# A change to a kernel

A Trainium2 kernel in Tile. Each change is traced through the code before it is run; then its result is given, and at the end why.

## The inputs

From the reference program:

~~~python
kernel_name = 'mk_conv_seq_d1_conv_nhwc128_f3ea0d'
~~~

The reference program's inputs, by name, type and shape:

~~~text
x: float32 [2, 256, 128, 128]
L0_conv_ln_t_w: float32 [128]
L0_conv_ln_t_b: float32 [128]
L0_conv_t_wi: float32 [384, 128]
L0_conv_t_bi: float32 [384]
L0_conv_t_wo: float32 [128, 128]
L0_conv_t_bo: float32 [128]
L0_conv_ln_f_w: float32 [128]
L0_conv_ln_f_b: float32 [128]
L0_conv_f_wi: float32 [384, 128]
L0_conv_f_bi: float32 [384]
L0_conv_f_wo: float32 [128, 128]
L0_conv_f_bo: float32 [128]
L0_conv_ln_n_w: float32 [128]
L0_conv_ln_n_b: float32 [128]
L0_conv_w1: float32 [512, 128]
L0_conv_b1: float32 [512]
L0_conv_w2: float32 [128, 512]
L0_conv_b2: float32 [128]
~~~

## The kernel

This version passes the check below. Parts that the changes do not touch are left out, as marked.

~~~python
import math
from contextlib import ExitStack
from functools import partial
import concourse.bass as bass
import concourse.tile as tile
from concourse import mybir
from concourse.masks import make_identity
from concourse._compat import with_exitstack
F32 = mybir.dt.float32
BF16 = mybir.dt.bfloat16
I32 = mybir.dt.int32
AF = mybir.ActivationFunctionType
ALU = mybir.AluOpType
AX = mybir.AxisListType
PSUM = bass.MemoryType.PSUM
DRAM = bass.MemoryType.DRAM
P = 128
H = 4
D = 32
BAND = 16
EPS = 1e-5
NEG = -1e38
NT = 4
GA = 8
GB = 16
RUN = 32
TURNED = 4
SAFE = 30.0
LIMIT = 60.0
BANK = 512
HALF = P // 2
LARGE = 1e20
EXP_SET = "natural_log_exp_and_others"
class Consts:
    pass
def load_constants(ctx, tc, x, t_wiT, t_woT, f_wiT, f_woT, w1T, w2T, cols, rows):
    nc = tc.nc
    B, T, FB, C = x.shape
    k = Consts()
    k.NI = w1T.shape[1] // P
    const = ctx.enter_context(tc.tile_pool(name="const", bufs=1))
    k.const = const
    sync, scalar = InOrder(tc, nc.sync), InOrder(tc, nc.scalar)
    k.x0 = const.tile([P, NT, NT, C], F32, name="x0")
    def tokens(g, n, queues):
        for i in range(NT):
            f = i // (T // P) * NT + g
            queues[i % 2].dma_start(k.x0[rows_of(i), :, g : g + n], BoundedPath.of_times(x[0], i, slice(f, f + n)))
    def weight(src, n, name, queue=sync):
        t = const.tile([P, n], F32, name=name)
        queue.dma_start(t, src)
        return t
    def rows_in(a, b):
        for i in range(a, b):
            sync.dma_start(k.rows[:, i, :], rows[i : i + 1, :].partition_broadcast(P).squeeze(1))
    def late_weights():
        k.w2T = const.tile([P, k.NI, C], F32, name="w2T_sb")
        sync.dma_start(k.w2T, w2T.rearrange("(j p) c -> p j c", p=P))
    tokens(0, 1, (sync, scalar))
    k.cols = const.tile([P, 16], F32, name="cols_sb")
# ... lines 61 to 66 left out
    k.rows = const.tile([P, 3, C], F32, name="rows_sb")
# ... lines 68 to 72 left out
    k.ones = const.tile([P, P], F32, name="ones")
    nc.vector.memset(k.ones, 1.0)
    k.ident = const.tile([P, P], F32, name="ident")
    make_identity(nc, k.ident)
    k.mhalf = const.tile([P, NT], F32, name="mhalf")
    nc.vector.memset(k.mhalf, -0.5)
    dram = ctx.enter_context(tc.tile_pool(name="dram", bufs=1, space=DRAM))
    k.x1 = [dram.tile([T, FB, C], F32, name=f"x1_{b}") for b in range(B)]
    return k
def shifted_path(tc, k, x, out):
    nc = tc.nc
    B, T, FB, C = x.shape
    NI = k.NI
    NC_T = T // P
    scale = 1.0 / math.sqrt(D)
    with ExitStack() as ctx:
        gconst = ctx.enter_context(tc.tile_pool(name="gconst", bufs=1))
        xpool = ctx.enter_context(tc.tile_pool(name="gx", bufs=3))
        work = ctx.enter_context(tc.tile_pool(name="gwork", bufs=3))
        small = ctx.enter_context(tc.tile_pool(name="gsmall", bufs=6))
        ps_s = ctx.enter_context(tc.tile_pool(name="gps_s", bufs=2, space=PSUM))
        ps = ctx.enter_context(tc.tile_pool(name="gps", bufs=4, space=PSUM))
        ident_b = gconst.tile([P, P], BF16, name="ident_b")
        nc.vector.tensor_copy(ident_b, k.ident)
        mask_t = gconst.tile([P, 3, P], BF16, name="mask_t")
# ... lines 98 to 103 left out
        mask_f = gconst.tile([P, NT, P], BF16, name="mask_f")
# ... lines 105 to 111 left out
        for i in (2, 7):
            t = gconst.tile([P, 1], F32, name=f"bqs{i}")
            nc.vector.tensor_scalar_mul(t, k.cols[:, i : i + 1], scale)
            bqs.append(t)
        def col(i):
            return k.cols[:, i : i + 1]
        def norm_transposed(src, w_col, b_col):
            stats = small.tile([P, NT, 6], F32, name="stats")
            mv = small.tile([P, NT, 2], F32, name="mv")
# ... lines 121 to 123 left out
            rstd = small.tile([P, NT], F32, name="rstd")
            nc.gpsimd.tensor_scalar(rstd, mv[:, :, 1], EPS, None, ALU.add)
            nc.gpsimd.tensor_tensor(rstd, rstd, k.mhalf, ALU.pow)
            xh = work.tile([P, NT, C], F32, name="xh")
            xp = ps.tile([P, NT * P], F32, name="xp", tag="ps")
# ... lines 129 to 133 left out
            xnT = work.tile([P, NT * P], F32, name="xnT")
            nc.scalar.activation(xnT, xp, AF.Identity, bias=col(b_col), scale=col(w_col))
            return xnT
        def attention(src, dst, which, banks, mask, exp_after):
# ... lines 138 to 140 left out
            qp = ps.tile([P, NT * P], F32, name="qp", tag="ps")
            nc.tensor.matmul(qp, wi[:, 0:C], xnT, start=True, stop=True)
            qT = work.tile([P, NT * P], F32, name="qT")
            nc.scalar.activation(qT, qp, AF.Identity, bias=bqs[which], scale=scale)
            kp = ps.tile([P, NT * P], F32, name="kp", tag="ps")
            nc.tensor.matmul(kp, wi[:, C : 2 * C], xnT, start=True, stop=True)
            kT = work.tile([P, NT * P], F32, name="kT")
            nc.scalar.activation(kT, kp, AF.Identity, bias=col(c0 + 3), scale=1.0)
            vp = ps.tile([P, NT, C], F32, name="vp", tag="ps")
# ... lines 150 to 153 left out
            v = work.tile([P, NT, C], F32, name="v")
            nc.vector.tensor_copy(v, vp)
            pT = {}
            for bi, (rows_, _) in enumerate(banks):
                nb = sum(len(ks) for _, _, ks in rows_)
                nr = len(rows_)
                for hp in range(H // 2):
                    sp = ps_s.tile([P, 2, 512], F32, name="sp")
# ... lines 162 to 175 left out
                    nmax = small.tile([P, 2, nr], F32, name="nmax")
# ... lines 177 to 187 left out
                    p = work.tile([P, 2, nb * P], F32, name="p", tag="p")
                    rsum = small.tile([P, 2, nr], F32, name="rsum")
# ... lines 190 to 214 left out
                    for j in range(2):
                        tp = ps.tile([P, 512], F32, name="tp", tag="ps")
# ... lines 217 to 220 left out
                        t = work.tile([P, nb * P], F32, name="pT", tag="pT", bufs=6)
# ... lines 222 to 226 left out
            op = ps.tile([P, NT * P], F32, name="op", tag="ps")
            for bi, (_, cols_) in enumerate(banks):
                for c, (ki, n, m, qi) in enumerate(cols_):
                    first = c == 0 or qi >= cols_[c - 1][3] + cols_[c - 1][2]
                    last = c == len(cols_) - 1 or cols_[c + 1][3] >= qi + m
                    for h in range(H):
                        r = slice(h * D, (h + 1) * D)
                        nc.tensor.matmul(
                            op[r, qi * P : (qi + m) * P], v[:, ki, r], pT[bi, h][:, n * P : (n + m) * P],
                            start=first, stop=last,
                        )
            oT = work.tile([P, NT * P], F32, name="oT")
            nc.scalar.activation(oT, op, AF.Identity, bias=col(c0 + 4), scale=1.0)
            yp = ps.tile([P, NT, C], F32, name="yp", tag="ps")
# ... lines 241 to 245 left out
        def order_act(ins, after):
            if after is not None:
                tc.add_manual_dep(
                    ins.ins, after.name,
                    mybir.DependencyInfo(mybir.DependencyClass.NoSync, mybir.DependencyReason.DATA),
                    reason="activation tables",
                )
# ... lines 253 to 257 left out
        for b in range(B):
            xv = x[b].rearrange("(o p) f c -> p o f c", p=P)
            x1v = k.x1[b].rearrange("(o p) f c -> p o f c", p=P)
            for f0 in range(0, FB, GA):
                xt = xpool.tile([P, GA, NC_T, C], F32, name="xt", tag="x")
                for o in range(NC_T):
                    nc.sync.dma_start(xt[:, :, o, :], xv[:, o, f0 : f0 + GA, :])
                for g in range(0, GA, seq_per):
                    cur = xt[:, g : g + seq_per].rearrange("p f o c -> p (f o) c")
                    rd = work.tile([P, NT, C], F32, name="rd")
# ... lines 268 to 277 left out
        for b in range(B):
            x1v = k.x1[b].rearrange("t f c -> f t c")
            outv = out[b].rearrange("t f c -> f t c")
            for t0 in range(0, T, GB):
                xt = xpool.tile([P, GB, C], F32, name="xb", tag="x")
                nc.sync.dma_start(xt, x1v[:, t0 : t0 + GB, :])
                x2 = xpool.tile([P, GB, C], F32, name="x2", tag="x2", bufs=2)
# ... lines 285 to 293 left out
                for g in range(0, GB, NT):
                    cur = x2[:, g : g + NT, :]
                    xnT = norm_transposed(lambda i: cur[:, i, :], 10, 11)
                    hT = work.tile([P, NI, NT * P], F32, name="hT", bufs=2)
                    for j in range(NI):
                        hp_ = ps.tile([P, NT * P], F32, name="hp", tag="ps")
# ... lines 300 to 303 left out
                    res = work.tile([P, NT, C], F32, name="res")
# ... lines 305 to 307 left out
                    zp = ps.tile([P, NT, C], F32, name="zp", tag="ps")
# ... lines 309 to 316 left out
def by_rows(t):
    return t.rearrange("p (t i q) -> p i t q", i=NT, q=D)
def by_tile(t):
    return t.rearrange("p (i t q) -> p i t q", i=NT, q=D)
class Group:
    four = None
    def __init__(self, path, src, dst, before=None, store=None):
        self.path, self.src, self.dst = path, src, dst
        self.before, self.store = before, store
    def load(self):
        if self.before is not None:
            self.before()
    def bias(self):
        pass
    def statistics(self):
        path, vector = self.path, self.path.vector
        self.mv = self.means()
        stats = path.small.tile([P, NT, 6], F32, name="stats")
        for i in range(NT):
            vector.bn_stats(stats[:, i, :], self.src()[:, i, :])
        for i in range(NT):
            vector.bn_aggr(self.mv[:, i, :], stats[:, i, :])
    def means(self):
        if self.four is None:
            return self.path.small.tile([P, NT, 2], F32, name="mv", bufs=16)
        if self is self.four.groups[0]:
            self.four.mv = self.path.small.tile([P, NT * NT, 2], F32, name="mvs", bufs=3)
        return self.four.part(self.four.mv, self)
    def root(self):
        path, gpsimd = self.path, self.path.gpsimd
        self.rstd = path.small.tile([P, NT], F32, name="rstd", bufs=16)
        gpsimd.tensor_scalar(self.rstd, self.mv[:, :, 1], EPS, None, ALU.add)
        gpsimd.tensor_tensor(self.rstd, self.rstd, path.k.mhalf, ALU.pow)
    def root_by_scalar(self, to=None):
        path, n = self.path, self.mv.shape[1]
        ln = path.small.tile([P, n], F32, name=f"lnv{n}")
        path.scalar.activation(ln, self.mv[:, :, 1], AF.Ln, bias=path.eps)
        self.root0 = path.small.tile([P, n], F32, name="root0") if to is None else to
        path.scalar.activation(self.root0, ln, AF.Exp, scale=-0.5)
    def root_in_spare(self):
        path = self.path
        self.root_by_scalar(path.ps[path.banks["b2"]][:, BANK - self.mv.shape[1] :])
    def root_in_bank(self):
        path = self.path
        self.root_by_scalar(path.ps[path.banks["b2"]][:, 0 : self.mv.shape[1]])
    def refine(self):
        path, vector, y, n = self.path, self.path.vector, self.root0, self.mv.shape[1]
        t = path.small.tile([P, n], F32, name=f"vy{n}")
        vector.scalar_tensor_tensor(t, self.mv[:, :, 1], EPS, y, ALU.add, ALU.mult)
        vector.scalar_tensor_tensor(t, t, -0.5, y, ALU.mult, ALU.mult)
        self.rstd = path.small.tile([P, n], F32, name="rstd" if n == NT else "rstds", bufs=16 if n == NT else 3)
        vector.scalar_tensor_tensor(self.rstd, t, 1.5, y, ALU.add, ALU.mult)
    def normalize(self):
# ... lines 370 to 372 left out
        xh = path.work.tile([P, NT * run], F32, name="xh", bufs=2)
# ... lines 374 to 381 left out
    def turn(self):
        path = self.path
        z = path.work.tile([P, H, P], F32, name="z", bufs=2)
        path.vector.transpose(
            z.rearrange("p c (t q) -> p c t q", q=D), self.xh
        )
        self.turned = path.dram.tile([H, D, NT, P], F32, name="turned")
        for i in range(NT):
            path.sync.dma_start(self.turned[:, :, i, :].rearrange("c a x -> a c x"), z[rows_of(i)])
    def fetch(self):
        path = self.path
        self.xnT = path.work.tile([P, NT * P], F32, name="xnT")
        path.sync.dma_start(self.xnT, self.turned.rearrange("c a i x -> (c a) (i x)"))
    def normalize_flat(self):
        path = self.path
        self.xh = path.work.tile([P, NT, P], F32, name="xh", bufs=2)
        for i in range(NT):
            path.vector.tensor_scalar(
                self.xh[:, i], self.src()[:, i], self.mv[:, i, 0:1], self.rstd[:, i : i + 1], ALU.subtract, ALU.mult
            )
    def turn_by_tensor(self, bank, engine):
        path = self.path
        self.turned = path.bank([P, NT, NT, D], "turn", bank)
        for i in range(NT):
            path.tensor.matmul(
                self.turned[:, i].rearrange("p i q -> p (i q)"), self.xh[:, i], path.k.ident, start=True, stop=True
            )
        self.xnT = path.work.tile([P, NT * P], F32, name="xnT")
        to = self.xnT.rearrange("p (i t q) -> p t i q", i=NT, q=D)
        (engine.copy if engine is path.scalar else engine.tensor_copy)(to, self.turned)
    def first_half(self):
        pass
    def first_function(self):
        pass
    def first_mask(self):
        pass
    def second_half(self):
        pass
    def second_function(self):
        pass
    def second_mask(self):
        pass
    def queries_keys(self):
        pass
    def take_query(self):
        pass
    def take_key(self):
        pass
    def values(self):
        pass
    def take_values(self):
        pass
    def weigh(self):
        pass
    def invert(self):
        pass
    def divide(self):
        pass
    def output(self):
        pass
    def finish(self):
        pass
class Four(Group):
    def __init__(self, path, groups):
        self.path, self.groups = path, groups
        for group in groups:
            group.four = self
    def part(self, tile, group):
        i = self.groups.index(group) * NT
        return tile[:, i : i + NT]
    def refine(self):
        super().refine()
        for group in self.groups:
            group.rstd = self.part(self.rstd, group)
class Attention(Group):
# ... lines 457 to 459 left out
    def bias(self):
        self.path.gpsimd.tensor_tensor(
            self.dst(), self.src(), self.path.k.orow[self.which].unsqueeze(1).to_broadcast([P, NT, P]), ALU.add
        )
    def queries_keys(self):
        path = self.path
        wf = path.k.wf[self.which]
        self.qp = path.bank([P, NT * P], "qp", self.place.get("qp", path.held.pop("qp", None)))
        product(path, self.qp, wf[:, 0:P], self.xnT)
        self.kp = path.bank([P, NT * P], "kp", self.place.get("kp"))
        product(path, self.kp, wf[:, P : 2 * P], self.xnT)
    def take_query(self):
        path = self.path
        self.qT = path.work.tile([P, NT * P], F32, name="qT")
        path.scalar.activation(self.qT, self.qp, AF.Identity, bias=path.k.bq[self.which], scale=1.0)
    def take_key(self):
        path = self.path
        self.kT = path.work.tile([P, NT * P], F32, name="kT")
        path.scalar.copy(self.kT, self.kp)
    def values(self):
        path = self.path
        wv = path.k.wf[self.which][:, 2 * P : 3 * P]
        self.vp = path.bank([P, NT, P], "vp", self.place.get("vp"))
        for i in range(NT):
            product(path, self.vp[:, i], self.xnT[:, i * P : (i + 1) * P], wv, turn=2 if i in self.swapped else 0)
    def take_values(self):
        path = self.path
        self.v = path.work.tile([P, NT, P], F32, name="v", bufs=4)
        path.scalar.copy(self.v, self.vp)
    def invert(self):
        path = self.path
        ln = path.work.tile([P, NT * P], F32, name="ln", bufs=2)
        path.scalar.activation(ln, self.rp, AF.Ln)
        self.r0 = path.work.tile([P, NT * P], F32, name="r0", bufs=2)
        path.scalar.activation(self.r0, ln, AF.Exp, scale=-1.0)
    def invert_exactly(self):
        self.r0 = None
        self.r = self.path.work.tile([P, NT * P], F32, name="ln", bufs=2)
        self.path.vector.reciprocal(self.r, self.rp)
    def divide(self):
        path, vector = self.path, self.path.vector
        if self.r0 is None:
            self.oT = path.work.tile([P, NT * P], F32, name="oT", bufs=2)
            u = path.work.tile([P, NT * P], F32, name="u", bufs=2)
# ... lines 504 to 507 left out
        u = path.work.tile([P, NT * P], F32, name="u", bufs=2)
        vector.scalar_tensor_tensor(u, self.rp, 2.0, self.r0, ALU.subtract, ALU.mult)
        self.oT = path.work.tile([P, NT * P], F32, name="oT", bufs=2)
        vector.tensor_tensor(by_rows(self.oT), by_tile(self.op), by_tile(u), ALU.mult)
    def output(self):
        path = self.path
        self.yp = path.bank([P, NT, P], "yp", self.place.get("yp", path.held.pop("yp", None)))
        for i in range(NT):
            product(path, self.yp[:, i], self.oT[:, i * P : (i + 1) * P], path.k.wn[self.which])
    def finish(self):
        self.path.vector.tensor_tensor(self.dst(), self.yp, self.dst(), ALU.add)
        if self.store is not None:
            self.store()
def rows_of(h):
    return slice(h * D, (h + 1) * D)
def product(path, out, weights, x, start=True, stop=True, turn=0):
    for c in range(P // D):
        path.tensor.matmul(out[rows_of(c)], weights[:, rows_of((c + turn) % NT)], x, start=start, stop=stop)
class OverTime(Attention):
# ... lines 527 to 529 left out
    def values(self):
        path = self.path
        wv = path.k.wf[self.which][:, 2 * P : 3 * P]
        self.vp = [path.bank([P, 2, P], "vp", self.place.get(f"vp{s}")) for s in range(2)]
        for i in range(NT):
            product(
                path, self.vp[i // 2][:, i % 2], self.xnT[:, i * P : (i + 1) * P], wv, turn=2 if i in self.swapped else 0
            )
    def take_values(self):
        path = self.path
        self.v = path.work.tile([P, NT, P], F32, name="v", bufs=4)
        for s in range(2):
            path.scalar.copy(self.v[:, 2 * s : 2 * s + 2], self.vp[s])
    def first_tiles(self):
        path = self.path
        self.p0 = path.work.tile([P, 2, H, 2 * P], F32, name="p0", tag="p", bufs=3)
        self.s0 = {h: path.bank([P, 2, 2 * P], "sp", path.banks[f"a{h}"]) for h in range(H)}
    def second_tiles(self):
        path = self.path
        self.p1 = path.work.tile([P, 2, H, 2, P], F32, name="p1", tag="h", bufs=2)
        self.s1 = {h: path.bank([P, 2, P], "sp", path.banks[f"b{h}"]) for h in range(H)}
    def first_scores(self, h, s, e):
        r, a = rows_of(h), 2 * s * P
        self.path.tensor.matmul(
            self.s0[h][e : e + HALF, s, e:], self.kT[r, a + e : a + e + HALF], self.qT[r, a + e : a + 2 * P],
            start=True, stop=True,
        )
    def second_scores(self, h, s, e):
        r, a, q = rows_of(h), (2 * s + 1) * P, P - HALF - e
        self.path.tensor.matmul(
            self.s1[h][e : e + HALF, s, q:], self.kT[r, a + q : a + q + HALF], self.qT[r, a + q : a + P],
            start=True, stop=True,
        )
    def first_weights(self, heads):
        for h in heads:
            self.path.scalar.activation(self.p0[:, :, h], self.s0[h], AF.Exp)
    def second_weights(self, heads):
        for h in heads:
            self.path.scalar.activation(self.p1[:, :, h, 0], self.s1[h], AF.Exp)
    def mask(self, blk, base=0):
        path = self.path
        path.gpsimd.affine_select(
            out=blk, in_=blk, compare_op=ALU.is_ge, fill=path.zero, base=base,
            pattern=[[0, 2], [0, H], [1, blk.shape[-1]]], channel_multiplier=-1,
        )
    def mask_first(self):
        self.mask(self.p0[:, :, :, 0:P])
    def mask_second(self):
        self.mask(self.p1[0:HALF, :, :, 0], -HALF)
        self.mask(self.p1[HALF:P, :, :, 0, 0:HALF])
    def add(self, s):
        self.path.gpsimd.tensor_tensor(self.p1[:, s, :, 1], self.p1[:, s, :, 0], self.p0[:, s, :, P : 2 * P], ALU.add)
# ... lines 582 to 600 left out
TIME_ORDER = """
# ... lines 602 to 604 left out
def time_scores(old, new):
    if new is not None:
        new.first_tiles()
    if old is not None:
        old.second_tiles()
    for kind, h, s, e in TIME_ORDER:
        if kind == "s" and old is not None:
            old.second_scores(int(h), int(s), int(e) * HALF)
        if kind == "f" and new is not None:
            new.first_scores(int(h), int(s), int(e) * HALF)
class OverBands(Attention):
# ... lines 616 to 632 left out
    def first_function(self):
        path = self.path
        for h in range(H - self.by_vector, H):
            sp = self.sp[h].rearrange("p (i q) -> p i q", i=NT)
            path.vector.scalar_tensor_tensor(
                sp, sp, LIMIT, path.band.unsqueeze(1).to_broadcast([P, NT, P]), ALU.min, ALU.add
            )
        for h in range(H):
            path.scalar.activation(self.p[:, h].rearrange("p i q -> p (i q)"), self.sp[h], AF.Exp)
    def first_mask(self):
        path = self.path
        for h in range(H - self.by_vector):
            blk = self.p[:, h]
            for s in (1, -1):
                path.gpsimd.affine_select(
                    out=blk, in_=blk, compare_op=ALU.is_ge, fill=path.zero, base=BAND,
                    pattern=[[0, NT], [-s, P]], channel_multiplier=s,
                )
    def first_half(self):
        self.p = self.path.work.tile([P, H, NT, P], F32, name="pf", tag="p", bufs=3)
        self.scores(range(H))
# ... lines 654 to 668 left out
class FeedForward(Group):
    last = False
    def bias(self):
        path = self.path
        path.gpsimd.tensor_tensor(
            self.dst(), self.src(), path.k.rows[:, 2:3, :].to_broadcast([P, NT, P]), ALU.add
        )
    def hidden(self, js):
        path = self.path
        for j in js:
            self.hp[j] = path.bank([P, NT * P], "hp")
            product(path, self.hp[j], path.k.w1f[:, j * P : (j + 1) * P], self.xnT)
    def gelus(self, js):
        path = self.path
        for j in js:
            path.scalar.activation(
                by_rows(self.hT[:, j, :]), by_tile(self.hp[j]), AF.Gelu,
                bias=path.k.b1[:, j : j + 1], scale=1.0,
            )
    def first_half(self):
        self.hp = {}
        self.hT = self.path.work.tile([P, self.path.k.NI, NT * P], F32, name="hT", tag="h", bufs=2)
        self.hidden((0, 1))
    def first_function(self):
        self.gelus((0, 1))
    def second_half(self):
        self.hidden((2, 3))
    def second_function(self):
        self.gelus((2, 3))
# ... lines 698 to 711 left out
    def divide(self):
        if self.last:
            for i in range(NT):
                dst = self.dst()[:, i]
                self.path.vector.tensor_tensor(dst, self.zps[i], dst, ALU.add)
        else:
            self.path.vector.tensor_tensor(self.dst(), self.zp, self.dst(), ALU.add)
        self.store()
class InOrder:
    def __init__(self, tc, engine):
        self.tc, self.engine = tc, engine
    def __getattr__(self, name):
        emit = getattr(self.engine, name)
        def pinned(*args, **kwargs):
            return self.tc.keep_in_program_order(emit(*args, **kwargs))
        return pinned
class BoundedPath:
    def __init__(self, ctx, tc, k):
        self.tc, self.nc, self.k = tc, tc.nc, k
        self.xpool = ctx.enter_context(tc.tile_pool(name="xpool", bufs=3))
        self.work = ctx.enter_context(tc.tile_pool(name="work", bufs=3))
        self.small = ctx.enter_context(tc.tile_pool(name="small", bufs=6))
        ps = ctx.enter_context(tc.tile_pool(name="ps", bufs=1, space=PSUM))
        self.ps = [ps.tile([P, BANK], F32, name=f"bank{i}", tag=f"bank{i}") for i in range(8)]
# ... lines 736 to 743 left out
        self.dram = ctx.enter_context(tc.tile_pool(name="turns", bufs=3, space=DRAM))
        self.zero = 0.0
        self.once = once = ctx.enter_context(tc.tile_pool(name="once", bufs=1))
        self.tests = once.tile([P, 6], F32, name="tests")
        self.eps = once.tile([P, 1], F32, name="eps")
        tc.nc.vector.memset(self.eps, EPS)
        self.band = once.tile([P, P], F32, name="band")
# ... lines 751 to 756 left out
    def turn_of_bank(self):
        i, self.next_bank = self.next_bank, (self.next_bank + 1) % 8
        return i
    def bank(self, shape, name, i=None):
        flat = self.ps[self.turn_of_bank() if i is None else i][:, 0 : math.prod(shape[1:])]
        if len(shape) == 2:
            return flat
        names = "abc"[: len(shape) - 1]
        sizes = dict(zip(names, shape[1:]))
        return flat.rearrange(f"p ({' '.join(names)}) -> p {' '.join(names)}", **sizes)
    @staticmethod
    def of_times(ap, i, f):
        o = ap.shape[0] // P
        return ap.rearrange("(o t q) f c -> o q t f c", o=o, q=D)[i % o][:, :, f]
    @staticmethod
    def of_bands(ap, a, n):
        return ap[a : a + n].rearrange("t (m q) c -> q (t m) c", q=D)
    def quad(self, held, name, bufs):
        held[name] = self.xpool.tile([P, NT, NT, P], F32, name=name, tag=name, bufs=bufs)
    def input_quad(self, held):
        self.inputs += 1
        if self.inputs % 5 == 0:
            held["x"] = self.k.x0
        else:
            self.quad(held, "x", 4)
    @staticmethod
    def longer(quad, i, a):
        return quad.rearrange("p s t c -> p (s t c)")[:, i * P - a : (i + 1) * P + D - a]
    def groups(self, x, out):
        nc, k = self.nc, self.k
        B, T, FB, C = x.shape
        NC_T = T // P
        for b in range(B):
            for f0 in range(0, FB, GA):
                held = {}
                def load(g, f0=f0, b=b, held=held):
                    if b == f0 == 0:
                        held["x"] = k.x0
                        return
                    if g == 0:
                        self.input_quad(held)
                    f = f0 + g // NC_T * NT
                    self.sync.dma_start(held["x"][rows_of(g)], self.of_times(x[b], g, slice(f, f + NT)))
                def store(g, f0=f0, b=b, held=held):
                    for i in range(NT if g % 2 else 0):
                        f = f0 + i // NC_T * NT + g
                        self.sync.dma_start(
                            self.of_times(k.x1[b], i, slice(f - 1, f + 1)), held["res"][rows_of(i), :, g - 1 : g + 1]
                        )
                def part(name, g, i=None, a=0, held=held):
                    if name == "res" and name not in held:
                        self.quad(held, "res", 2)
                    if i is not None:
                        return self.longer(held[name], i * NT + g, a)
                    return held[name][:, :, g]
                for g in range(NT):
                    yield OverTime(self, partial(part, "x", g), partial(part, "res", g), partial(load, g), partial(store, g))
        for b in range(B):
            for r0 in range(0, T, RUN):
                run = []
                for t0 in range(r0, r0 + RUN, GB):
                    held = {}
                    def load(g, t0=t0, b=b, held=held):
                        if g == 0:
                            self.input_quad(held)
                            self.quad(held, "x2", 2 * RUN // GB)
                        self.sync.dma_start(
                            held["x"][rows_of(g)].rearrange("q g t c -> q (g t) c"),
                            self.of_bands(k.x1[b], t0 + NT * g, NT),
                        )
                    def store(g, t0=t0, b=b, held=held):
                        last = b == B - 1 and t0 == T - GB
                        n = 1 if last and g > 1 else 2
                        for i in range(NT if (g + 1) % n == 0 else 0):
                            queue = self.scalar if last and g == NT - 1 and i % 2 else self.sync
                            queue.dma_start(
                                self.of_bands(out[b], t0 + NT * i + g + 1 - n, n),
                                held["res"][rows_of(i), g + 1 - n : g + 1].rearrange("q g t c -> q (g t) c"),
                            )
                    def part(name, g, i=None, a=0, held=held):
                        if name == "res" and name not in held:
                            self.quad(held, "res", 2)
                        if i is not None:
                            return self.longer(held[name], g * NT + i, a)
                        return held[name][:, g]
                    run += [(g, part, load, store) for g in range(NT)]
                for g, part, load, _ in run:
                    yield OverBands(self, partial(part, "x", g), partial(part, "x2", g), partial(load, g))
                for g, part, _, store in run:
                    yield FeedForward(self, partial(part, "x2", g), partial(part, "res", g), None, partial(store, g))
    def warm(self, banks):
        for i in banks:
            n = 3 if i in (0, 1, 4, 5) else 2
            bank = self.bank([P, n, P], "warm", i)
            self.tensor.matmul(
                bank, self.k.ones, self.k.ident.unsqueeze(1).to_broadcast([P, n, P]), start=True, stop=True
            )
    def stay_warm(self, n, column):
        for i in range(n):
            product(self, column, self.k.ident, self.k.ones[:, 0:1])
    def fold(self, a, engine):
        k, C = self.k, P
        wf = self.once.tile([P, 3 * C], F32, name=f"wf{a}")
        col = k.cols[:, 5 * a : 5 * a + 1]
        engine.tensor_scalar(wf[:, 0:C], k.wiT[a][:, 0:C], col, 1.0 / math.sqrt(D), ALU.mult, ALU.mult)
        engine.tensor_scalar(wf[:, C : 3 * C], k.wiT[a][:, C : 3 * C], col, None, ALU.mult)
        k.wf.append(wf)
    def fold_products(self, a, bank):
        k, C = self.k, P
        self.bp = bank[:, 0:2]
        for j in range(2):
            self.tensor.matmul(
                self.bp[:, j : j + 1], k.wiT[a][:, 2 * j * C : (2 * j + 1) * C], k.cols[:, 5 * a + 1 : 5 * a + 2],
                start=True, stop=True,
            )
    def fold_bias(self, a):
        k = self.k
        bq = self.once.tile([P, 1], F32, name=f"bq{a}")
        self.vector.tensor_scalar(
            bq, self.bp[:, 0:1], k.cols[:, 5 * a + 2 : 5 * a + 3], 1.0 / math.sqrt(D), ALU.add, ALU.mult
        )
        k.bq.append(bq)
    def fold_value(self, a):
        c = 5 * a + 4
        self.bv = self.once.tile([P, 1], F32, name=f"bv{a}")
        self.scalar.activation(self.bv, self.bp[:, 1:2], AF.Identity, bias=self.k.cols[:, c : c + 1])
    def fold_row(self, a):
        k = self.k
        if a == 0:
            self.orow = self.once.tile([P, 2, P], F32, name="orow")
        row = self.orow[:, a]
        self.gpsimd.tensor_scalar(row, k.ones, self.bv, None, ALU.mult)
        k.orow.append(row)
    def fold_output(self, bank):
        self.op = self.halves(bank)[:, 0]
        for a in range(2):
            self.tensor.matmul(self.op[:, a], self.k.orow[a], self.k.woT[a], start=True, stop=True)
    def add_rows(self):
        self.vector.tensor_tensor(self.orow, self.op, self.k.rows[:, 0:2, :], ALU.add)
    def fold_back(self, a, engine):
        k = self.k
        wn = self.once.tile([P, P], F32, name=f"wn{a}")
        engine.tensor_scalar(wn, k.woT[a], -1.0, None, ALU.mult)
        k.wn.append(wn)
    def halves(self, bank):
        return bank.rearrange("p (u a q) -> p u a q", u=2, q=P)
    def square_keys(self):
        k, C = self.k, P
        self.squares = self.halves(self.ps[self.banks["b1"]])
        for a in range(2):
            wk = k.wf[a][:, C : 2 * C]
            self.tensor.matmul(self.squares[:, 0, a], wk, wk, start=True, stop=True)
        brp = self.squares[0:1, 1]
        for a in range(2):
            self.tensor.matmul(brp[:, a], k.bq[a], k.ident, start=True, stop=True)
        self.br = self.once.tile([1, 2, P], F32, name="br")
        self.scalar.copy(self.br, brp)
    def square_queries(self):
        k, C = self.k, P
        self.gq = [self.halves(self.ps[self.banks["a2"]])[:, 1, 0], self.squares[:, 1, 1]]
        for a in range(2):
            wq = k.wf[a][:, 0:C]
            self.tensor.matmul(self.gq[a], wq, wq, start=True, stop=False)
        for a in range(2):
            self.tensor.matmul(self.gq[a], self.br[:, a], self.br[:, a], start=False, stop=True)
    def take_squares(self):
        self.gs = self.once.tile([P, 2, 2, P], F32, name="gs")
        self.scalar.copy(self.gs[:, 0], self.squares[:, 0])
        for a in range(2):
            self.scalar.copy(self.gs[:, 1, a], self.gq[a])
    def test(self, a):
        k, vector, C = self.k, self.vector, P
        gk, gq = self.gs[:, 0, a], self.gs[:, 1, a]
        vector.tensor_tensor(gk, gq, gk, ALU.mult)
        for h in range(H):
            r = rows_of(h)
            vector.tensor_reduce(self.tests[r, 3 * a : 3 * a + 1], gk[r, r], AX.X, ALU.add)
        for j, w in ((1, k.wf[a][:, 2 * C : 3 * C]), (2, k.woT[a])):
            self.scalar.activation(gq, w, AF.Square, accum_out=self.tests[:, 3 * a + j : 3 * a + j + 1])
    def verdict(self):
        vector, C = self.vector, P
        tp = self.bank([P, 6], "tp")
        self.tensor.matmul(tp, self.k.ones, self.tests, start=True, stop=True)
        ok = self.once.tile([P, 6], F32, name="ok")
        for a in range(2):
            vector.tensor_scalar(
                ok[:, 3 * a : 3 * a + 1], tp[:, 3 * a : 3 * a + 1], SAFE * SAFE / (C * (C + 1)), None, ALU.is_le
            )
            vector.tensor_scalar(
                ok[:, 3 * a + 1 : 3 * a + 3], tp[:, 3 * a + 1 : 3 * a + 3], LARGE, None, ALU.is_le
            )
        allok = self.once.tile([P, 1], F32, name="allok")
        vector.tensor_reduce(allok, ok, AX.X, ALU.min)
        self.flag = self.k.const.tile([P, 1], I32, name="flag")
        vector.tensor_copy(self.flag, allok)
    def fold_hidden(self, bank):
        k = self.k
        b1p = self.ps[bank][:, BANK - k.NI :]
        for j in range(k.NI):
            self.tensor.matmul(
                b1p[:, j : j + 1], k.w1T[:, j * P : (j + 1) * P], k.cols[:, 11:12], start=True, stop=True
            )
        k.b1 = self.once.tile([P, k.NI], F32, name="b1")
        self.vector.tensor_tensor(k.b1, b1p, k.cols[:, 12 : 12 + k.NI], ALU.add)
    def fold_first(self, half):
        k, n = self.k, self.k.NI * P // 2
        if half == 0:
            k.w1f = self.once.tile([P, k.NI * P], F32, name="w1f")
        c = slice(half * n, (half + 1) * n)
        self.gpsimd.tensor_scalar(k.w1f[:, c], k.w1T[:, c], k.cols[:, 10:11], None, ALU.mult)
    def start(self, groups):
        first, second, third, fourth, fifth = groups[:5]
        b = self.banks
        for group in groups[: 2 * NT]:
            group.load()
        self.k.load_w1T()
        for group in groups[2 * NT : 3 * NT]:
            group.load()
        self.warm((0, 1, 5, 2))
        first.statistics()
        self.fold(0, self.vector)
        first.root_by_scalar()
        first.refine()
        first.normalize_flat()
        first.turn_by_tensor(4, self.scalar)
        self.fold_products(0, self.ps[0])
        self.warm((7,))
        second.statistics()
        self.fold_bias(0)
        second.root_by_scalar()
        self.fold_value(0)
        Attention.place = dict(qp=2, kp=3, vp0=6, vp1=7)
        first.queries_keys()
        first.take_query()
        first.take_key()
        first.values()
        first.take_values()
        second.refine()
        second.normalize_flat()
        self.fold_back(0, self.gpsimd)
        self.fold(1, self.gpsimd)
        self.fold_back(1, self.gpsimd)
        self.fold_row(0)
        third.statistics()
        third.root()
        time_scores(None, first)
        second.turn_by_tensor(b["b0"], self.vector)
        self.fold_products(1, self.ps[7])
        self.stay_warm(4, self.ps[7][:, BANK - 1 :])
        self.fold_bias(1)
        Attention.place = dict(qp=b["b3"], kp=b["b1"], vp0=b["b0"], vp1=b["b2"])
        first.first_weights(first.early)
        first.first_weights(first.late)
        self.fold_value(1)
        fourth.statistics()
        fourth.root()
        self.fold_row(1)
        first.mask_first()
        second.queries_keys()
        second.take_query()
        second.take_key()
        third.normalize_flat()
        second.values()
        second.take_values()
        fifth.statistics()
        self.hand_banks_on()
    def hand_banks_on(self):
        b = self.banks
        self.banks = dict(
            a1=b["b3"], a2=b["a2"], b0=b["a0"], b3=b["a3"], a0=b["a1"], a3=b["b1"], b1=b["b0"], b2=b["b2"]
        )
    def run(self, x, out):
        groups = list(self.groups(x, out))
        def do(n, *names):
            if 0 <= n < len(groups):
                for name in names:
                    getattr(groups[n], name)()
        def at(n, kind):
            return 0 <= n < len(groups) and isinstance(groups[n], kind)
        def do_at(n, kind, *names):
            if at(n, kind):
                do(n, *names)
        for i in range(len(groups) - 2):
            if at(i, OverBands) and at(i + 1, OverBands):
                groups[i].follow = ("yp", "qp")
        run0 = [i for i in range(len(groups)) if at(i, OverBands)][: RUN // NT]
        times = range(3 * NT, run0[-1] + 1)
        fours = {i + NT - 1: Four(self, groups[i : i + NT]) for i in times[::NT]}
        A, k = RUN // NT, self.k
        early = [i for i in range(3, len(groups)) if at(i, FeedForward) and at(i - 3, OverBands)]
        def statistics_of_feed(n):
            if n + 5 in early:
                do(n + 5, "statistics")
            if at(n + 4, FeedForward) and n + 4 not in early:
                do(n + 4, "statistics", "root")
        groups[-1].last = True
        ff = [i for i in range(len(groups)) if at(i, FeedForward)][2:]
        self.start(groups)
        for n in range(len(groups) + 2):
            feeds = [at(n - 2 + i, FeedForward) for i in range(5)]
            bands = [at(n - 2 + i, OverBands) for i in range(5)]
            turn = feeds[2] and bands[1]
            old, new = (groups[i] if at(i, OverTime) else None for i in (n, n + 1))
            if bands[2] and feeds[1]:
                self.scalar.preload_act_table_set(EXP_SET)
            if n + 4 in early:
                do(n + 4, "root")
            do(n, "first_half", "first_function", "first_mask")
            if n == 0:
                do(3, "normalize_flat")
            if 0 < n < 3 * NT - 5:
                do(n + 5, "statistics")
            if n + 2 * NT in times:
                do(n + 2 * NT, "statistics")
            if old is not None or new is not None:
                time_scores(old, new)
                b = self.banks
                Attention.place = dict(yp=b["b0"], rp=b["b3"], op=b["a1"], qp=b["a2"], kp=b["b1"], vp0=b["b0"], vp1=b["b2"])
            else:
                Attention.place = {}
            if old is not None:
                old.second_weights(old.late)
                if n == 0:
                    do(4, "root_in_spare")
                if n + 2 < TURNED:
                    groups[n + 2].turn_by_tensor(b["b0"], self.vector)
                if n == 0:
                    self.fold_output(self.ps[b["b3"]])
                    self.fold_hidden(b["b3"])
                    self.add_rows()
                    do(4, "refine")
                if n == run0[0] - 1:
                    self.square_queries()
                do(n - 2, "output")
            if new is not None:
                new.first_weights(new.early[:1])
            if old is not None:
                old.second_weights(old.early)
                old.mask_second()
                old.add(0)
                old.add(1)
            if new is not None:
                new.first_weights(new.early[1:])
            if n == 1:
                do(5, "root_in_spare", "refine")
            if 0 < n < 3 * NT - 5:
                do(n + 5, "root_in_bank")
            if n + 2 * NT in fours:
                fours[n + 2 * NT].root_in_bank()
            if n == run0[0] - 1:
                self.take_squares()
            if turn:
                do(n, "second_half", "second_function")
            if n + 3 >= TURNED:
                do_at(n + 3, OverTime, "fetch")
            do_at(n + 2, (OverBands, FeedForward), "fetch")
            if n == 3:
                k.late_rows()
            if n == 5:
                k.late_weights()
            for i in (2 * n + 12, 2 * n + 13) if n < 2 else (n + 14,):
                do(i, "load")
            do_at(n + 3, (OverBands, FeedForward), "normalize", "turn")
            do_at(n + 4, OverTime, "normalize", "turn")
            if old is not None:
                do(n - 2, "finish")
            if n == 0:
                do(5, "statistics")
            elif n + 5 < 3 * NT:
                do(n + 5, "refine")
            if n + 2 * NT in fours:
                fours[n + 2 * NT].refine()
            if not bands[2] and not turn:
                statistics_of_feed(n)
            do(n - 1, "weigh")
            do(n - 1, "invert_exactly" if turn else "invert")
            if new is not None:
                new.first_weights(new.late)
            if bands[2] or turn:
                do(n - 2, "output", "finish")
            if n == len(groups):
                self.bounded = self.nc.values_load(self.flag[0:1, 0:1], min_val=0, max_val=1)
            do(n - 1, "divide")
            if bands[2] or turn:
                statistics_of_feed(n)
            if not turn:
                do(n, "second_half", "second_function")
            if n in run0:
                do(n, "bias")
            if not bands[2] and old is None:
                do_at(n, FeedForward, "bias")
                do_at(n + A, OverBands, "bias")
                if at(n - 1, FeedForward) and at(n - 2, OverBands):
                    do_at(n + A - 1, OverBands, "statistics", "root")
                if not turn:
                    do_at(n + A, OverBands, "statistics", "root")
            do_at(n + 2, OverTime, "queries_keys", "take_query", "take_key")
            do_at(n + 1, OverBands, "queries_keys", "take_query", "take_key")
            if n == run0[0] - 2:
                self.square_keys()
            if n in run0[3:5]:
                self.fold_first(n - run0[3])
            for i in range(2):
                if n == ff[i]:
                    self.test(i)
            if n == ff[2]:
                self.verdict()
            do_at(n, OverTime, "bias")
            if new is not None:
                new.mask_first()
            if not bands[2] and not turn and old is None:
                do(n - 2, "output", "finish")
            do_at(n + 2, OverTime, "values", "take_values")
            do_at(n + 1, OverBands, "values", "take_values")
            if old is not None or new is not None:
                self.hand_banks_on()
def bounded_path(tc, k, x, out):
    with ExitStack() as ctx:
        path = BoundedPath(ctx, tc, k)
        path.run(x, out)
        return path.bounded
@with_exitstack
def conv_seq_kernel(
    ctx: ExitStack,
    tc: tile.TileContext,
    x: bass.AP,
    t_wiT: bass.AP,
    t_woT: bass.AP,
    f_wiT: bass.AP,
    f_woT: bass.AP,
    w1T: bass.AP,
    w2T: bass.AP,
    cols: bass.AP,
    rows: bass.AP,
    out: bass.AP,
):
    k = load_constants(ctx, tc, x, t_wiT, t_woT, f_wiT, f_woT, w1T, w2T, cols, rows)
    bounded = bounded_path(tc, k, x, out)
    with tc.If(bounded < 1):
        shifted_path(tc, k, x, out)
def kernel(**inputs):
    import numpy as np
    import concourse.bacc as bacc
    from concourse.bass_utils import run_bass_kernel_spmd
    a = {k.removeprefix("L0_conv_"): np.asarray(v) for k, v in inputs.items()}
    C = a["x"].shape[-1]
    columns = []
    for k in ("t", "f"):
        columns += [a[f"ln_{k}_w"], a[f"ln_{k}_b"], *a[f"{k}_bi"].reshape(3, C)]
    columns += [a["ln_n_w"], a["ln_n_b"], *a["b1"].reshape(-1, C)]
    arrays = {
        "x": a["x"],
        "t_wiT": a["t_wi"].T,
        "t_woT": a["t_wo"].T,
        "f_wiT": a["f_wi"].T,
        "f_woT": a["f_wo"].T,
        "w1T": a["w1"].T,
        "w2T": a["w2"].T,
        "cols": np.stack(columns, axis=1),
        "rows": np.stack([a["t_bo"], a["f_bo"], a["b2"]]),
    }
    arrays = {f"in_{k}": np.ascontiguousarray(v) for k, v in arrays.items()}
    nc = bacc.Bacc("TRN2", target_bir_lowering=False, num_devices=1)
    args = [
        nc.dram_tensor(k, v.shape, mybir.dt.from_np(v.dtype), kind="ExternalInput").ap()
        for k, v in arrays.items()
    ]
    args.append(nc.dram_tensor("out", a["x"].shape, F32, kind="ExternalOutput").ap())
    with tile.TileContext(nc, schedule_with_timeline_sim=True) as tc:
        conv_seq_kernel(tc, *args)
    r = run_bass_kernel_spmd(nc, [arrays], core_ids=[0])
    return r.results[0]["out"]
~~~

## The check

Each version is built for the chip and then run in the instruction-level simulator with its race detector on. The run must end, and the outputs must be finite and agree with the reference within bounds. A version can fail by a data race, a semaphore race, a deadlock, NaN or inf, wrong values, a read of memory that it has not written, or a refusal by the build. The simulator fills memory that was never written with NaN and refuses most reads of bytes that still belong to an earlier tile. Tile gives a tile its slot at its first write; tiles of one tag take their slots in the order in which the code first writes them, while other ready work may be reordered; a deadlock over slots is found when the kernel is built. The race detector takes semaphore waits and drains, with what follows from them, as order. Queue order serves between TensorE's matmuls and transposes, except in the row-tile case below; on another engine it does not order a compute instruction's write after an earlier compute instruction's read, whatever the distance. It also counts as data races, when nothing orders them, two engines on one PSUM bank and 32-partition quadrant, reads included; two matmuls from different row tiles of one tiling mode into one bank and quadrant; and two Pool instructions in which different Q7 cores both read or both write the same 16 partitions, the cores being counted from each operand's start partition. A wait on an engine's compute instruction covers its earlier compute instructions. Most reads of SBUF or PSUM bytes last written under another tensor's name are refused, padding included.

## Change 1, to the kernel above

~~~diff
--- before.py
+++ after.py
@@ -965,14 +965,17 @@
         c = slice(half * n, (half + 1) * n)
         self.gpsimd.tensor_scalar(k.w1f[:, c], k.w1T[:, c], k.cols[:, 10:11], None, ALU.mult)
     def start(self, groups):
-        first, second, third, fourth, fifth = groups[:5]
+        first, second, third, fourth, fifth, sixth = groups[:6]
         b = self.banks
         for group in groups[: 2 * NT]:
             group.load()
         self.k.load_w1T()
         for group in groups[2 * NT : 3 * NT]:
             group.load()
-        self.warm((0, 1, 5, 2))
+        for i in (5, 2):
+            self.vector.memset(self.ps[i][:, 0 : 3 * P], 0.0)
+        self.warm((0, 1))
+        self.stay_warm(11, self.ps[4][:, 0:1])
         first.statistics()
         self.fold(0, self.vector)
         first.root_by_scalar()
@@ -1002,7 +1005,6 @@
         time_scores(None, first)
         second.turn_by_tensor(b["b0"], self.vector)
         self.fold_products(1, self.ps[7])
-        self.stay_warm(4, self.ps[7][:, BANK - 1 :])
         self.fold_bias(1)
         Attention.place = dict(qp=b["b3"], kp=b["b1"], vp0=b["b0"], vp1=b["b2"])
         first.first_weights(first.early)
@@ -1019,6 +1021,8 @@
         second.values()
         second.take_values()
         fifth.statistics()
+        fifth.root()
+        sixth.statistics()
         self.hand_banks_on()
     def hand_banks_on(self):
         b = self.banks
@@ -1062,8 +1066,6 @@
             if n + 4 in early:
                 do(n + 4, "root")
             do(n, "first_half", "first_function", "first_mask")
-            if n == 0:
-                do(3, "normalize_flat")
             if 0 < n < 3 * NT - 5:
                 do(n + 5, "statistics")
             if n + 2 * NT in times:
@@ -1076,15 +1078,13 @@
                 Attention.place = {}
             if old is not None:
                 old.second_weights(old.late)
-                if n == 0:
-                    do(4, "root_in_spare")
                 if n + 2 < TURNED:
                     groups[n + 2].turn_by_tensor(b["b0"], self.vector)
                 if n == 0:
                     self.fold_output(self.ps[b["b3"]])
                     self.fold_hidden(b["b3"])
                     self.add_rows()
-                    do(4, "refine")
+                    do(3, "normalize_flat")
                 if n == run0[0] - 1:
                     self.square_queries()
                 do(n - 2, "output")
@@ -1097,8 +1097,8 @@
                 old.add(1)
             if new is not None:
                 new.first_weights(new.early[1:])
-            if n == 1:
-                do(5, "root_in_spare", "refine")
+            if n == 0:
+                do(5, "root_in_spare")
             if 0 < n < 3 * NT - 5:
                 do(n + 5, "root_in_bank")
             if n + 2 * NT in fours:
@@ -1121,7 +1121,7 @@
             if old is not None:
                 do(n - 2, "finish")
             if n == 0:
-                do(5, "statistics")
+                do(5, "refine")
             elif n + 5 < 3 * NT:
                 do(n + 5, "refine")
             if n + 2 * NT in fours:
~~~

### Trace

1. Hunks in order.
 - (a) `start` unpacks six groups.
 - (b) `self.warm((0, 1, 5, 2))` becomes two VectorE memsets of `ps[5]` and `ps[2]`, columns 0:384, then `warm((0, 1))` and `stay_warm(11, self.ps[4][:, 0:1])`.
 - (c) The four-trip `stay_warm` on column 511 of `ps[7]` goes.
 - (d) `fifth.root()` (tag `rstd`, GpSimd) and `sixth.statistics()` (tags `stats`, `mv`) are added at the end of `start`.
 - (e) At n == 0, group 3's `normalize_flat` (tag `xh`) moves from after `first_half` to after `add_rows`.
 - (f) Group 4's `root_in_spare` and `refine` at n == 0 go.
 - (g) Group 5's `root_in_spare` moves from n == 1 to n == 0 (bank b2, columns 508:512).
 - (h) At n == 0, `do(5, "statistics")` becomes `do(5, "refine")`.

2. Memset legality. The operand is `[P, 384]` F32, 1536 bytes inside one 2 KiB bank. The Trainium skill's PSUM page lets VectorE write PSUM with 4-byte dtypes, so the instruction is legal. `self.vector` is used elsewhere as an `InOrder` proxy, and `__getattr__` forwards `memset`. Each bank is one tile with its own tag, `tag=f"bank{i}"` with `bufs=1`, so being first written by VectorE takes no other bank's slot.

3. Does something need the bytes that `warm` used to fill? `first_scores` writes rows 0..63, columns 0..255 for e = 0, and rows 64..127, columns 64..255 for e = 64, in each s block of 256 columns. Rows 64..127 of columns 0..63 and 256..319 stay unwritten, yet `AF.Exp` reads all of `self.s0[h]`. Old `warm` gave bank 5 n = 3, columns 0..383, all 1.0 (ones times identity). The memset covers exactly 0..383 with 0.0, so exp gives 1 there in place of e. `mask_first` then fills key > query in columns 0:P of each block: rows 64..127 against columns 0..63 satisfy col − row < 0 and become zero. The stale value never counts.

4. Bank 2: old coverage was 256 columns, now 384, a superset. `Attention.place = dict(qp=2, ...)` then makes `queries_keys` write all 512 columns on all four quadrants, and `take_query` reads those. The initial `self.banks` map is left out, but no byte that used to be initialised in banks 2 or 5 has lost its writer.

5. Do the missing matmul writes change accumulation bits? The first matmuls on these banks, `product` by default and the scores, carry `start=True`. That overwrites whatever the bits say. The only `start=False` matmuls shown in `BoundedPath` are in `square_queries`, preceded by `start=True` on the same region. No group accumulates onto the memset.

6. Collision on banks 5 and 2: VectorE memset against the TensorE `qp` or score writes. These are accesses to the same tile, and Tile serialises any same-bank pair of two engines within a tensor, so a wait is emitted. `warm((0, 1))` and bank 4 are other banks.

7. `stay_warm(11, ps[4][:, 0:1])`: 11 × 4 matmuls, each with weights `ident[:, 32c:32c+32]`, x `ones[:, 0:1]`, output `[32, 1]` at partitions 32c. K is 128 throughout, so there is one row tile and the column tile equals the output's start partition. `k.ident` and `k.ones` are made in `load_constants`. `first.turn_by_tensor(4, self.scalar)` afterwards writes 4 × 128 columns of bank 4 with `start=True`, K = 128, before the scalar copy reads. TensorE to TensorE on one row tile is covered by queue order, as the check states.

8. The removed `stay_warm` on bank 7, column 511: who read it? `fold_products(1, self.ps[7])` uses columns 0:2, `vp1=7` uses 0..255, and `warm((7,))` covers 0..255. Of the later full-width uses, scores in s0 cover columns 64..255 of each block on all rows, and `qp`, `turned` write all 512. Nothing read that column for its stale content. The waits it carried served only its own operands.

9. `fifth.root()`: reads `self.mv`, written one line earlier by `fifth.statistics()`. `four` is None, since `times` starts at 3·NT = 12, so `mv` is a `[P, 4, 2]` tile. `root` writes `rstd` with two GpSimd instructions, all from partition 0, SBUF only. Equal start partitions give each core its own 16 partitions. Consumer: at n == 0 `do_at(n + 4, OverTime, "normalize", "turn")`. The body of `normalize` is partly left out, but `rstd` from `root` feeds `normalize` for feed groups too (`do(n + 4, "statistics", "root")`). The dropped group 4 refine left only `root0` and `rstd`; `rstd` has its replacement.

10. `sixth.statistics()`: group 5's source must be loaded. `for group in groups[: 2 * NT]: group.load()` covers groups 0..7, and group 4's load with g == 0 makes the quad shared by 4..7. `fifth.statistics()` already needed all four quadrants of that quad. `stats` has six buffers and this is the sixth use; each frees after its `bn_aggr`. `mv` has 16, `rstd` 16, with six in flight.

11. Group 5's root at n == 0. `root_by_scalar` reads `self.mv` (step 10), writes `lnv4`, then Exp to `ps[b2][:, 508:512]`. What else is in b2 then? `place` for n = 0 uses b0, b3, a1, a2, b1, and `vp1=b2`; the last is written only by `values` at the end of the trip. Earlier, `second_tiles` puts a score block in b2 columns 0..255, read by `second_weights(old.early)`, before this call on the same in-order ScalarE. Between root and refine: `finish` for n − 2 does nothing, and group 4's `normalize` does not name b2 in the printed lines. `refine` reads b2 as its only PSUM input, legal for VectorE. Its waits come from Tile, as does the later `vp1` write after it.

12. Is `refine` once and in time? n == 0 takes `do(5, "refine")`; the `elif` starts at n = 1 with group 6, whose statistics and `root_in_bank` also run at n = 1. Group 5's `normalize` occurs at n = 1, after n = 0's refine. Group 6 needs nothing from the removed n == 1 line. No group misses an `rstd`.

13. Group 3's moved `normalize_flat` and the two `xh` slots. First writes run: first, second, third in `start`, group 3 at n = 0, group 4 at n = 0, group 5 at n = 1. Third's slot is released by `groups[2].turn_by_tensor` at n = 0, issued before both remaining writes; group 3 takes second's slot, freed in `start`. Group 4 takes third's, freed. Group 5 takes group 4's, freed by group 4's `turn` at n = 0, which precedes group 5's `normalize` call. Does VectorE wait on itself? Before group 3's operation stand the turn copy (waits for TensorE on third's `xh`) and `add_rows` (waits for `fold_output`, fed by `fold_row(1)`, GpSimd in `start`). None waits for group 3's `xh`. No cycle forms.

14. GpSimd order: `fold_row(1)`, `mask_first` (waits for `first_weights`), `fifth.root()`, then `mask_second`. Its feeders precede it on every engine, so the new VectorE wait for group 4's `rstd` closes.

15. Weighing. No fault found. The riskiest new access is group 5's root in b2 columns 508:512 at n == 0, held until `refine`; it closes because `vp1=b["b2"]` is first written by `values` after that line. Next is bank 5's uncovered triangle, closed by the memset over `0 : 3 * P`. The unseen bank map and `normalize` body leave some doubt. The forecast is that the version passes.

Verdict before the run: it passes the check (chance of passing: 88 in 100).

### Result

The version passed the check. It also gave the right result on a Trainium2 chip.

## Why change 1 passed

A near version read memory that it had not written, or went out of bounds:

~~~text
RuntimeError: Attempt to read data for psum tensor bank5_115 (id: 6) accessed memory that's partially uninitialized
~~~

From that version to this one:

~~~diff
--- before.py
+++ after.py
@@ -973,6 +973,8 @@
         for group in groups[2 * NT : 3 * NT]:
             group.load()
+        for i in (5, 2):
+            self.vector.memset(self.ps[i][:, 0 : 3 * P], 0.0)
         self.warm((0, 1))
-        self.stay_warm(11, self.ps[5][:, 0:1])
+        self.stay_warm(11, self.ps[4][:, 0:1])
         first.statistics()
         self.fold(0, self.vector)
~~~

The easiest place to break is bank 5. `first_scores` writes rows 64 to 127 only from column 64 of each 256-column block (`self.s0[h][e : e + HALF, s, e:]` with e = 64). `first_weights` still passes the whole `self.s0[h]` to `AF.Exp`. Columns 0..63 and 256..319 of those rows therefore need an earlier writer.

In the passing kernel that writer was `self.warm((0, 1, 5, 2))`, with n = 3 for bank 5, columns 0..383. Here it is `self.vector.memset(self.ps[i][:, 0 : 3 * P], 0.0)`, over the same columns. `mask_first` later zeroes the resulting weights, since column minus row is negative there.

The near version has `warm((0, 1))` and `self.stay_warm(11, self.ps[5][:, 0:1])`, which fills only column 0 of bank 5. Columns 1..63 and 256..319 stay unwritten, and the message names `bank5_115` as "partially uninitialized". The reader is not named; it is likely the Exp, though the left-out bank map keeps this from being read off the page.

The deciding rule, that a read of memory never written is refused, comes from the check and the message. Of the four banks with n = 3, 0 and 1 are still warmed, and `turn_by_tensor(4, self.scalar)` writes all 512 columns of bank 4.

The trace in hindsight. The forecast was right. Step 3 decided it: it found the unwritten rows and columns, the memset's range and the mask. Step 15 says "bank 5's uncovered triangle"; the region is two 64 by 64 squares, rows 64..127 of columns 0..63 and 256..319, as step 3 itself gives. Step 15 also ranked columns 508:512 of b2 above bank 5, while the near run failed on bank 5. Steps 3, 4 and 11 lean on the left-out initial `self.banks` map, and steps 9, 11 and 13 on the left-out `normalize` body. The pass settles, for the simulator, the moved root, refine and `xh` uses; the chip run gave the right result as well. Whether bank 2's memset is needed is not run; `queries_keys` with `qp=2` writes all 512 columns.

To carry over. When warm-up matmuls on PSUM banks are moved or dropped, check whether they were also the first writer of parts that later partial score matmuls skip and a whole-tile activation reads, even if a mask discards those values.
